# Graph network: convolution layers, edge attention with feed-forward, and gated GAT

A Trainium2 kernel in raw Bass, and a series of changes to it. Each change is traced through the code, then its result is given.

The kernel keeps 50 node tiles in SBUF and visits the edges in 52 turns of 16 slots. For each slot, GpSimd gathers 128 table rows into `ring` through indices in `idx_now`, TensorE multiplies them with a one-hot matrix into PSUM, and VectorE adds the result to the node tile in `ACC`. Dense layers run tile by tile: TensorE turns a tile, ScalarE evacuates it, TensorE multiplies, and VectorE writes the result, which SP stores where it becomes the next gather table. Attention and GAT passes weigh the rows or the one-hots first, and the layer norms with a gain work through the scratch tile `mid`. Counting semaphores such as `sums_ready`, `idx_copied`, `d_post` and `y_ready` order the engines, and `Steps` numbers VectorE's own dependent instructions.

## The inputs

The reference program's inputs, by name, type and shape:

~~~text
x: float32 [6250, 256]
src: int32 [100000]
dst: int32 [100000]
L0_gnn_W1: float32 [256, 128]
L0_gnn_b1: float32 [128]
L0_gnn_W2: float32 [128, 64]
L0_gnn_b2: float32 [64]
L0_gnn_W3: float32 [64, 32]
L0_gnn_b3: float32 [32]
L0_gnn_W4: float32 [32, 64]
L0_gnn_b4: float32 [64]
L0_gnn_W5: float32 [64, 128]
L0_gnn_b5: float32 [128]
L0_gnn_W6: float32 [128, 256]
L0_gnn_b6: float32 [256]
L1_gnn_W: float32 [256, 256]
L1_gnn_b: float32 [256]
L2_gnn_Wq: float32 [256, 256]
L2_gnn_Wk: float32 [256, 256]
L2_gnn_Wv: float32 [256, 256]
L2_gnn_Wo_w: float32 [256, 256]
L2_gnn_Wo_b: float32 [256]
L2_gnn_ln1_g: float32 [256]
L2_gnn_ln1_b: float32 [256]
L2_gnn_ln2_g: float32 [256]
L2_gnn_ln2_b: float32 [256]
L2_gnn_ffn_w1: float32 [256, 512]
L2_gnn_ffn_b1: float32 [512]
L2_gnn_ffn_w2: float32 [512, 256]
L2_gnn_ffn_b2: float32 [256]
L3_gnn_W: float32 [256, 256]
L3_gnn_att_src: float32 [256]
L3_gnn_att_dst: float32 [256]
L3_gnn_bias: float32 [256]
L3_gnn_W_ih: float32 [1024, 256]
L3_gnn_W_hh: float32 [1024, 256]
~~~

## The kernel

This version passes the check below. Parts that the changes do not touch are left out, as marked.

~~~python
from contextlib import ExitStack
import concourse.bass as bass
from concourse import mybir
F32 = mybir.dt.float32
I32 = mybir.dt.int32
BF16 = mybir.dt.bfloat16
ALU = mybir.AluOpType
ACT = mybir.ActivationFunctionType
AX = mybir.AxisListType
DVE = mybir.EngineType.DVE
PE = mybir.EngineType.PE
ds = bass.ds
P = 128
N = 6250
E = 100000
D = 256
TILES = -(-N // P)
TP = TILES + TILES % 2
NP = TP * P
CHUNKS = -(-E // P)
U = 16
HALF = U // 2
TURNS = -(-(CHUNKS + TILES - 1) // U)
VISITS = TURNS * U
VT = -(-(VISITS + U) // P) * P
VB = VT // P
CROWS = CHUNKS + 2
NO_NODE = 1 << 20
HEADS = 8
HD = D // HEADS
EC, EP = 800, 125
SUM_BANKS = 4
SBANK = 4
BIAS_W = {"L0_gnn_b1": 128, "L0_gnn_b2": 64, "L0_gnn_b3": 32, "L0_gnn_b4": 64, "L0_gnn_b5": 128,
          "L0_gnn_b6": 256, "L1_gnn_b": 256, "L2_gnn_Wo_b": 256, "L2_gnn_ln1_g": 256, "L2_gnn_ln1_b": 256,
          "L2_gnn_ln2_g": 256, "L2_gnn_ln2_b": 256, "L2_gnn_ffn_b2": 256, "L3_gnn_bias": 256}
EPS = 1e-5
class Steps:
    def __init__(self, eng, sem):
        self.eng, self.sem, self.base, self.n, self.i, self.per = eng, sem, 0, 0, None, 0
    def link(self, ins):
        ins.then_inc(self.sem, 1)
        self.n += 1
        self.eng.wait_ge(self.sem, self.base + self.n if self.i is None else self.i * self.per + (self.base + self.n))
    def enter(self, i, per):
        self.base += self.n
        self.i, self.per, self.n = i, per, 0
    def leave(self, turns):
        assert self.n == self.per, (self.n, self.per)
        self.base += self.per * turns
        self.n, self.i = 0, None
def build_program(nc, a, out, last_stage=99):
    ctx = ExitStack()
    with ctx:
        def sb(name, shape, dt=F32):
            return ctx.enter_context(nc.sbuf_tensor(name, shape, dt))
        def sem(name):
            return ctx.enter_context(nc.semaphore(name))
        X = sb("X", [P, TP * D])
        ACC = sb("ACC", [P, TP * (D + HEADS)])
        S = sb("S", [P, (VISITS + HALF) * HEADS])
        ring = sb("ring", [P, U, D + HEADS])
        idx_tab = sb("idx_tab", [P, VT], I32)
# ... lines 64 to 102 left out
        def accv(lo, n, dt=F32, p=P):
            v = ACC[0:p, lo:lo + n]
            return v if dt == F32 else v.bitcast(dt)
# ... lines 106 to 150 left out
        bank = [ctx.enter_context(nc.psum_tensor(f"bank{i}", [P, 512], F32)) for i in range(8)]
        edges_d = nc.dram_tensor("edges_d", (CROWS, 2 * P), I32).ap()
        widths = [128, 64, 32, 32, 64, 128, 256]
        tables = [nc.dram_tensor(f"table{p}", (NP, w), F32).ap() for p, w in enumerate(widths)]
        k_table = nc.dram_tensor("k_table", (NP, D), F32).ap()
        v_table = nc.dram_tensor("v_table", (NP, D), F32).ap()
        xp_table = nc.dram_tensor("xp_table", (NP, D), F32).ap()
        hi_rows = nc.dram_tensor("hi_rows", (VT, P), BF16).ap()
        AW = D + HEADS
        GW = D + 1
        accoff = [0, 0, 0, 0, 1600, 4800, 0]
        def acc_tile(p, t):
            return ACC[:, ds(t * widths[p] + accoff[p], widths[p])]
# ... lines 164 to 309 left out
        def setup_tensor(pe):
# ... lines 311 to 317 left out
            for n, (_, src) in enumerate(nat_blocks):
                if n >= 2:
                    pe.wait_ge(weight_copied, n - 1)
                pe.transpose(bank[n % 2][:, 0:P], src, ident[:, 0:P]).then_inc(weight_turned, 1)
            for db in range(2):
                for k in range(2):
# ... lines 324 to 335 left out
            pe.matmul(bank[3][0:TILES, 0:P], zero_b[:, 0:TILES], zero_b, start=False, stop=True,
                      skip_group_check=True).then_inc(setup_pe, 1)
            pe.wait_ge(setup_dve, 2)
            pe.transpose(bank[4][:, 0:TILES], hist, ident[0:TILES, 0:TILES]).then_inc(setup_pe, 1)
            pe.matmul(bank[5][0:TILES - 1, 0:1], tri[0:TILES, 0:TILES - 1], small[0:TILES, 20:21], start=True,
                      stop=True).then_inc(setup_pe, 1)
            pe.wait_ge(setup_dve, 4)
            for k in range(VB):
# ... lines 344 to 363 left out
        def setup_scalar(act):
            act.sem_inc(d_evac, 2)
            act.sem_inc(ot_copied, 2)
            act.sem_inc(src_copied, 2)
            act.sem_inc(h_done, 2)
            act.sem_inc(gates_ready, 2)
            for n, (dst, _) in enumerate(nat_blocks):
                act.wait_ge(weight_turned, n + 1)
                act.copy(dst, bank[n % 2][:, 0:P]).then_inc(weight_copied, 1)
            act.wait_ge(weight_turned, len(nat_blocks) + 1)
            act.copy(L3T[:, :, D:D + 2], bank[2][:, 0:4].rearrange("p (b k) -> p b k", b=2)).then_inc(weight_copied, 1)
        roots = [0, 0]
        def inverse_root(v, st, x, tmp, n):
# ... lines 377 to 385 left out
        def take_root(act, x, tmp):
            roots[1] += 1
            act.wait_ge(root_asked, roots[1])
            act.activation(tmp, x, ACT.Sqrt).then_inc(root_taken, 1)
        def setup_vector(v, st):
# ... lines 391 to 394 left out
            v.sem_inc(weights_minus, 2)
            v.memset(S[:, VISITS * HEADS:], 0.0).then_inc(tail_set, 1)
            v.wait_ge(consts_set, 8)
            st.link(v.tensor_copy(viota, viota_i))
# ... lines 399 to 445 left out
            st.link(v.tensor_scalar(hi_i_rows, edge_i[:, :, 0:P], 7, None, ALU.arith_shift_right))
            v.tensor_copy(hi_b_rows, hi_i_rows).then_inc(hi_rows_set, 1)
            for k in range(VB):
                v.wait_ge(setup_pe, 5 + 2 * k + 1)
                v.tensor_copy(idx_tab[:, k * P:(k + 1) * P], bank[2 * (k % 2)][:, 0:P]).then_inc(setup_dve, 1)
                v.wait_ge(setup_pe, 5 + 2 * k + 2)
                v.tensor_tensor(dloc[:, k * P:(k + 1) * P], bank[2 * (k % 2) + 1][:, 0:P], dnext[:, k * P:(k + 1) * P],
                                ALU.subtract).then_inc(setup_dve, 1)
            v.wait_ge(setup_dve, 6 + 2 * VB)
            v.wait_ge(setup_pe, 6 + 2 * VB)
            st.link(v.tensor_scalar(small[:, 25:26], small[:, 17:18], float(P - 1), None, ALU.is_equal))
            for k in range(2):
                st.link(v.tensor_tensor(dnext[:, k * h:(k + 1) * h], bank[4 + k][:, 0:h], dloc[:, k * h:(k + 1) * h],
                                        ALU.not_equal))
            st.link(v.tensor_scalar(dnext, dnext, small[:, 25:26], None, ALU.max))
            st.link(v.tensor_scalar(dlast[:, :], dloc[:, :], 1.0, None, ALU.add))
            st.link(v.tensor_tensor(dlast[:, :], dlast[:, :], dnext, ALU.mult))
            st.link(v.tensor_scalar(dlast[:, :], dlast[:, :], -1.0, None, ALU.add))
        def gather_rows(pool, g, table, w, used, base, stored, stored_sem=table_out):
            with pool.Fori(0, TURNS) as i:
                for h in range(2):
                    pool.wait_ge(used, i * U + (base + h * HALF + HALF))
                    pool.tensor_copy(idx_now[:, h * HALF:(h + 1) * HALF],
                                     idx_tab[:, ds(i * U + h * HALF, HALF)]).then_inc(idx_copied, 1)
                    pool.wait_ge(idx_copied, i * 2 + (g * 2 * TURNS + h + 1))
                    pool.wait_ge(stored_sem, stored)
                    pool.sem_inc(gathers_asked, 1)
                    for j in range(h * HALF, (h + 1) * HALF):
                        nc.gpsimd.indirect_dma_start(ring[:, j, 0:w], None, table,
                                                     bass.IndirectOffsetOnAxis(idx_now[:, j:j + 1], 0)
                                                     ).then_inc(rows_in[j], 16)
        def load_tiles(eng, regs, i, lo, n):
            eng.load(regs[0:n], tile_of[0:1, ds(i * U + lo, n)])
            return [eng.snap(r, min_val=0, max_val=TILES - 1) for r in regs[0:n]]
        def sum_tensor(pe, p, g, m, oh_base):
            w = widths[p]
            with pe.Fori(0, TURNS) as i:
                for j in range(U):
                    pe.wait_ge(rows_in[j], i * 16 + 16 * (g * TURNS + 1))
                    pe.wait_ge(onehot_ready, i * U + (oh_base + j + 1))
                    pe.wait_ge(sums_added, i * U + (m * VISITS + j + 1))
                    pe.matmul(bank[SBANK + j % SUM_BANKS][:, 0:w], onehot[:, j, :], ring[:, j, 0:w], start=True,
                              stop=True).then_inc(sums_ready, 1)
        def build_onehot(v, i, j, ahead, table=None):
            v.tensor_scalar(onehot[:, (j + ahead) % U, :], iota[:, :], (dloc if table is None else table)[:, ds(i * U + j + ahead, 1)],
                            None, ALU.is_equal).then_inc(onehot_ready, 1)
        def sum_vector(v, p, m, regs):
# ... lines 493 to 495 left out
            with v.Fori(0, TURNS) as i:
                tile = load_tiles(v, regs, i, 0, U)
                for j in range(U):
                    build_onehot(v, i, j, HALF)
                    v.wait_ge(sums_ready, i * U + (U + m * VISITS + j + 1))
                    v.wait_ge(sums_added, i * U + (SUM_BANKS + m * VISITS + j))
                    acc = acc_tile(p, tile[j])
                    v.tensor_tensor(acc, acc, bank[SBANK + j % SUM_BANKS][:, 0:w], ALU.add).then_inc(sums_added, 1)
        def by_pairs(eng, body, st=None, per=0):
            with eng.Fori(0, TP // 2 - 1) as i:
                if st is not None:
                    st.enter(i, per)
                body(i * 2, False)
                if st is not None:
                    st.leave(TP // 2 - 1)
            body(TP - 2, True)
# ... lines 512 to 521 left out
        def dense_tensor(pe, q, w_in, weights, w_out, read_out=None):
# ... lines 523 to 541 left out
            by_pairs(pe, body)
        def bring(eng, q, src, w, given=None, base=0):
            with eng.Fori(0, TP // 2) as i:
                for u in range(2):
                    eng.wait_ge(d_turned, i * 2 + (q * TP + u + 1))
                    if given is not None:
                        eng.wait_ge(given, i * 2 + (base + u + 1))
                    eng.tensor_copy(pre[:, u, 0:w], src(i * 2 + u)).then_inc(d_pre, 1)
        def evacuate(act, q, w_in, func, t, u):
            kb = -(-w_in // P)
            kw = min(w_in, P)
            act.wait_ge(d_turned, t + (q * TP + 3))
            act.activation(turned[0:kw, u, 0:kb, :], bank[u][0:kw, 0:kb * P].rearrange("p (k n) -> p k n", k=kb),
                           func).then_inc(d_evac, 1)
        def dense_scalar(act, q, w_in, func):
            with act.Fori(0, TP // 2) as i:
                for u in range(2):
                    act.wait_ge(d_product, i * 2 + (q * TP + u + 1))
                    evacuate(act, q, w_in, func, i * 2 + u, u)
        def table_sync(sp, done, base, table, w, off, sem_out):
            with sp.Fori(0, TP // 2) as i:
                sp.wait_ge(done, i * 2 + (base + 2))
                sp.dma_start(table[ds(i * 2 * P, 2 * P), :].rearrange("(t p) d -> p t d", p=P),
                             ACC[:, ds(i * 2 * w + off, 2 * w)].rearrange("p (t d) -> p t d", t=2)).then_inc(sem_out, 16)
        def acc_of(p):
            return lambda t: acc_tile(p, t)
        def x_of(t):
            return X[:, ds(t * D, D)]
        def col(tab, t, w=1):
            return tab[:, ds(t * w, w)]
        def norm_factors(v, st):
            even, odd = moments[:, :, 1], moments[:, :, 4]
            st.link(v.tensor_tensor(mean[:, :], even, odd, ALU.add))
            st.link(v.tensor_scalar(mean[:, :], mean[:, :], 0.5, None, ALU.mult))
            st.link(v.tensor_tensor(root[:, :], even, mean[:, :], ALU.subtract))
            st.link(v.tensor_tensor(root[:, :], root[:, :], root[:, :], ALU.mult))
            st.link(v.tensor_tensor(rstd[:, :], moments[:, :, 2], moments[:, :, 5], ALU.add))
            st.link(v.scalar_tensor_tensor(out=rstd[:, :], in0=rstd[:, :], scalar=1.0 / D, in1=root[:, :],
                                           op0=ALU.mult, op1=ALU.add))
            st.link(v.tensor_scalar(rstd[:, :], rstd[:, :], EPS, None, ALU.add))
            inverse_root(v, st, rstd[:, :], root[:, :], TP)
            st.link(v.scalar_tensor_tensor(out=shift[:, :], in0=mean[:, :], scalar=-1.0, in1=rstd[:, :],
                                           op0=ALU.mult, op1=ALU.mult))
        def after(v, st, q, per, post, pre_=None):
            def body(t, last):
                for u in range(2):
                    if pre_ is not None and not last:
                        v.wait_ge(d_turned, t + (q * TP + u + 3))
                        pre_(t + (u + 2), u)
                    v.wait_ge(d_product, t + (q * TP + u + 3))
                    post(t + u, u)
            if pre_ is not None:
                v.wait_ge(d_turned, q * TP + 2)
                pre_(0, 0)
                pre_(1, 1)
            by_pairs(v, body, st, per)
        def scaled_layer_in(v, p, bname):
            w = widths[p]
            def f(t, u):
                v.scalar_tensor_tensor(out=pre[:, u, 0:w], in0=acc_tile(p, t), scalar=col(dis, t), in1=bias[bname][:, :],
                                       op0=ALU.mult, op1=ALU.add).then_inc(d_pre, 1)
            return f
        def product_scaled(v, p):
            def f(t, u):
                v.tensor_scalar(acc_tile(p, t), bank[2 + u][:, 0:widths[p]], col(dis, t), None, ALU.mult).then_inc(d_post, 1)
            return f
        def product_biased(v, st, p, bname):
            w = widths[p]
            def f(t, u):
                st.link(v.scalar_tensor_tensor(out=mid[:, u, 0:w], in0=bank[2 + u][:, 0:w], scalar=col(dis, t),
                                               in1=bias[bname][:, :], op0=ALU.mult, op1=ALU.add))
                v.tensor_scalar(acc_tile(p, t), mid[:, u, 0:w], 0.0, col(dis, t), ALU.max, ALU.mult).then_inc(d_post, 1)
            return f
        def residual_in(v, st, bname, relu):
            def f(t, u):
                st.link(v.scalar_tensor_tensor(out=mid[:, u, :], in0=bank[2 + u][:, 0:D], scalar=col(dis, t),
                                               in1=bias[bname][:, :], op0=ALU.mult, op1=ALU.add))
                if relu:
                    st.link(v.tensor_scalar(mid[:, u, :], mid[:, u, :], 0.0, None, ALU.max))
                st.link(v.tensor_tensor(x_of(t), mid[:, u, :], x_of(t), ALU.add))
                v.bn_stats(col(moments[:, :, :].rearrange("p t s -> p (t s)"), t, 6), x_of(t)).then_inc(d_post, 1)
            return f
        def norm_x(v, st, q):
            v.wait_ge(d_post, q * TP + 2)
            norm_factors(v, st)
            with v.Fori(0, TP // 2) as i:
                for u in range(2):
                    t = i * 2 + u
                    v.tensor_scalar(x_of(t), x_of(t), col(rstd, t), col(shift, t), ALU.mult, ALU.add).then_inc(x_ready, 1)
        def scale_rows(act, p, sem_done):
            with act.Fori(0, TP // 2) as i:
                for u in range(2):
                    t = i * 2 + u
                    act.wait_ge(x_ready, t + 1)
                    act.activation(acc_tile(p, t), x_of(t), ACT.Copy, scale=col(dis, t)).then_inc(sem_done, 1)
# ... lines 637 to 646 left out
        OH_SUM = VISITS + HALF
        OH_TWO = VISITS + U
        OT_PASS = 2 * (2 * TURNS + 1)
        h3_done = sem("h3_done")
        t7_done = sem("t7_done")
        def turn_onehots(pe, i, h, o, r, hh):
            for q in range(2):
                pe.wait_ge(onehot_ready, i * U + (o + h * HALF + 4 * q + 4))
                pe.wait_ge(ot_copied, i * 4 + (r * OT_PASS + 2 * h + q + 1))
                for c in range(4):
                    t = pe.transpose(bank[q][:, c * P:(c + 1) * P], onehot[:, hh * HALF + 4 * q + c, :], ident[:, 0:P])
                t.then_inc(ot_turned, 1)
        def copy_turned(act, i, h, r, m, hh):
            for q in range(2):
                act.wait_ge(ot_turned, i * 4 + (r * OT_PASS + 2 * h + q + 1))
                act.wait_ge(sums_ready, i * U + (m * VISITS + h * HALF + HALF))
                act.copy(onehotT[:, hh, 4 * q:4 * q + 4, :], bank[q][:, :].rearrange("p (c n) -> p c n", c=4)
                         ).then_inc(ot_copied, 1)
# ... lines 665 to 676 left out
        def score_scalar(act, r, m):
            copy_turned(act, 0, 0, r, m, 0)
            with act.Fori(0, TURNS) as i:
                for h in range(2):
                    copy_turned(act, i, h + 1, r, m, 1 - h)
# ... lines 682 to 695 left out
        def running_max(v, st, run_, dst_, tmp_):
            k = 1
            while k < P:
                st.link(v.tensor_tensor(tmp_[:, :, k:P], dst_[:, :, k:P], dst_[:, :, 0:P - k], ALU.is_equal))
                st.link(v.tensor_tensor(tmp_[:, :, k:P], tmp_[:, :, k:P], run_[:, :, 0:P - k], ALU.mult))
                st.link(v.tensor_tensor(run_[:, :, k:P], run_[:, :, k:P], tmp_[:, :, k:P], ALU.max))
                k *= 2
        def blocks(x):
            return x.rearrange("p (b n) -> p b n", n=P)
        GROUP = 4 * P // HEADS
        GROUPS = VISITS // GROUP
# ... lines 707 to 727 left out
        def segment_pool(pool):
            pool.wait_ge(scores_done, VISITS)
            with pool.Fori(0, GROUPS) as g:
                pool.wait_ge(hs_turned, g + 1)
                pool.tensor_copy(st_d.rearrange("p (v h) -> p v h", h=HEADS),
                                 dloc[:, ds(g * GROUP, GROUP)].unsqueeze(2).to_broadcast([P, GROUP, HEADS])
                                 ).then_inc(hs_d, 1)
# ... lines 735 to 742 left out
        def sweep_tensor(pe, o, s, w, src):
            with pe.Fori(0, TURNS) as i:
                for h in range(2):
                    pe.wait_ge(sweep_max, i * U + (s * VISITS + h * HALF + HALF))
                    for j in range(HALF):
                        pe.wait_ge(onehot_ready, i * U + (o + h * HALF + j + 1))
# ... lines 749 to 751 left out
        def sweep_vector(v, s, w, dst, regs):
# ... lines 753 to 758 left out
            with v.Fori(0, TURNS) as i:
                tile = load_tiles(v, regs, i, 0, U)
                for h in range(2):
# ... lines 762 to 764 left out
                    for j in range(HALF):
                        v.wait_ge(sweep_max, i * U + (U + s * VISITS + h * HALF + j - 3))
                        m = part[j % 4][:, ds(tile[h * HALF + j] * w, w)]
                        v.tensor_tensor(m, m, bank[h][:, j * w:(j + 1) * w], ALU.max).then_inc(sweep_max, 1)
        def join_parts(v, st, s, w, dst):
            v.wait_ge(sweep_max, U + (s + 1) * VISITS)
            for k in range(3):
                st.link(v.tensor_tensor(dst[:, 0:TP * w], dst[:, 0:TP * w],
                                        ringf[:, 2560 + k * TP * HEADS:2560 + k * TP * HEADS + TP * w], ALU.max))
        EXPAND_AT, MINUS_AT = 2, 6
# ... lines 775 to 792 left out
        def attention_main(pe, i, h, j):
            k = h * HALF + j
            pe.wait_ge(rows_used, i * U + (U + VISITS + k + 1))
            pe.wait_ge(sums_added, i * U + (7 * VISITS + k + 1))
            s = bank[SBANK + j % SUM_BANKS]
            pe.matmul(s[:, 0:AW], onehot[:, k, :], ring[:, k, :], start=True, stop=True).then_inc(sums_ready, 1)
        def gat_main(pe, i, h, j):
            k = h * HALF + j
            pe.wait_ge(rows_in[k], i * 16 + 16 * (9 * TURNS + 1))
            pe.wait_ge(scaled_ready, i * U + (k + 1))
            pe.wait_ge(sums_added, i * U + (8 * VISITS + k + 1))
            s = bank[SBANK + j % SUM_BANKS]
            scaled = message[:, j % 4, 0:P]
            pe.matmul(s[:, 0:GW], scaled, ring[:, k, 0:GW], start=True, stop=True).then_inc(sums_ready, 1)
        def weighted_scalar(act, r, m, b):
            def exps(i, h, hh):
# ... lines 809 to 821 left out
        def attention_minus(v, st, i, h, hh):
            v.wait_ge(expand_ready, i * 2 + (h + 1))
            x = minus[:, hh, :]
            st.link(v.tensor_tensor(x, S[:, ds(i * (U * HEADS) + h * HALF * HEADS, HALF * HEADS)],
                                    bank[2 + hh][:, 0:HALF * HEADS], ALU.subtract))
            v.tensor_scalar(x, x, 0.0, None, ALU.min).then_inc(weights_minus, 1)
# ... lines 828 to 835 left out
        def weighted_vector(v, st, b, m, aw, minus_, steps, prepare, regs):
# ... lines 837 to 839 left out
            with v.Fori(0, TURNS) as i:
                st.enter(i, 2 * steps)
                tile = load_tiles(v, regs, i, 0, U)
                def add(k):
                    v.wait_ge(sums_ready, i * U + (U + m * VISITS + k + 1))
                    v.wait_ge(sums_added, i * U + (SUM_BANKS + (7 + b) * VISITS + k))
                    acc = ACC[:, ds(tile[k] * aw, aw)]
                    v.tensor_tensor(acc, acc, bank[SBANK + k % SUM_BANKS][:, 0:aw], ALU.add).then_inc(sums_added, 1)
                    build_onehot(v, i, k, U)
# ... lines 849 to 859 left out
        def weigh_rows(v, i, h, j):
            k = h * HALF + j
            v.wait_ge(rows_in[k], i * 16 + 16 * (8 * TURNS + 1))
            rows = ring[:, k, 0:D].rearrange("p (h d) -> p h d", h=HEADS)
            v.tensor_tensor(rows, rows, ring[:, k, D:AW].unsqueeze(2).to_broadcast([P, HEADS, HD]),
                            ALU.mult).then_inc(rows_used, 1)
        def weigh_onehot(v, i, h, j):
            k = h * HALF + j
            v.tensor_scalar(message[:, j % 4, 0:P], onehot[:, k, :], weight[:, h, j:j + 1], None, ALU.mult
                            ).then_inc(scaled_ready, 1)
        SCALE = float(HD) ** -0.5
# ... lines 871 to 880 left out
        def kv_sync(sp, q):
            for u in range(2):
                sp.sem_inc(kv_out[u], 32)
            with sp.Fori(0, TP // 2) as i:
                for u in range(2):
                    sp.wait_ge(d_post, i * 2 + (q * TP + u + 3))
                    for k, table in enumerate((k_table, v_table)):
                        sp.dma_start(table[ds(i * 2 * P + u * P, P), :], kv_stage[:, k, u, :]).then_inc(kv_out[u], 16)
        def y_of(t):
            return ACC[:, ds(t * D, D)]
        moments_f = moments[:, :, :].rearrange("p t s -> p (t s)")
        def attention_out(v, st, q):
            v.wait_ge(weights_ready, 2 * TURNS + 1)
            def heads_in(t, u):
                rec = small[:, 32 + 8 * u:40 + 8 * u]
                st.link(v.tensor_scalar(rec, ACC[:, ds(t * AW + D, HEADS)], 1e-8, None, ALU.add))
                st.link(v.reciprocal(rec, rec))
                v.tensor_tensor(pre[:, u, :].rearrange("p (h d) -> p h d", h=HEADS),
                                ACC[:, ds(t * AW, D)].rearrange("p (h d) -> p h d", h=HEADS),
                                rec.unsqueeze(2).to_broadcast([P, HEADS, HD]), ALU.mult).then_inc(d_pre, 1)
            def residual(t, u):
                st.link(v.tensor_tensor(mid[:, u, :], bank[2 + u][:, 0:D], bias["L2_gnn_Wo_b"][:, :], ALU.add))
                v.tensor_tensor(y_of(t), mid[:, u, :], x_of(t), ALU.add).then_inc(y_ready, 1)
                v.wait_ge(y_ready, t + 1)
                v.bn_stats(col(moments_f, t, 6), y_of(t)).then_inc(d_post, 1)
            after(v, st, q, 6, residual, heads_in)
        def norm_gain(v, st, t, u, src, gain, offset):
            st.link(v.tensor_scalar(mid[:, u, :], src, col(rstd, t), col(shift, t), ALU.mult, ALU.add))
            st.link(v.tensor_tensor(mid[:, u, :], mid[:, u, :], gain, ALU.mult))
        def norm_y(v, st, q):
            v.wait_ge(d_post, q * TP + 2)
            norm_factors(v, st)
            with v.Fori(0, TP // 2) as i:
                st.enter(i, 4)
                for u in range(2):
                    t = i * 2 + u
                    norm_gain(v, st, t, u, y_of(t), bias["L2_gnn_ln1_g"][:, :], None)
                    v.tensor_tensor(y_of(t), mid[:, u, :], bias["L2_gnn_ln1_b"][:, :], ALU.add).then_inc(y_ready, 1)
                st.leave(TP // 2)
        def ffn_tensor(pe, q):
            def first(t, u):
                pe.wait_ge(d_evac, t + (q * TP + 3))
                pe.wait_ge(h_done, t + 1)
                for f in range(4):
                    for k in range(2):
                        m = pe.matmul(bank[2 + u][:, f * P:(f + 1) * P], fw1[:, k, f * P:(f + 1) * P],
                                      turned[:, u, k, :], start=(k == 0), stop=(k == 1))
                m.then_inc(h_product, 1)
            def second(t, u):
                pe.wait_ge(h_done, t + 3)
                pe.wait_ge(d_post, t + (q * TP + 1))
                for f in range(4):
                    m = pe.matmul(bank[4 + u][:, 0:D], hidden[:, u, f, :], fw2[:, f, :], start=(f == 0), stop=(f == 3))
                m.then_inc(d_product, 1)
            def body(t, last):
                for u in range(2):
                    if not last:
                        dense_turn(pe, q, D, t + (u + 2), u)
                    if not (last and u):
                        first(t + (u + 1), 1 - u)
                    second(t + u, u)
            pe.wait_ge(ffn_in, 32)
            pe.wait_ge(d_post, q * TP + 2)
            dense_turn(pe, q, D, 0, 0)
            dense_turn(pe, q, D, 1, 1)
            first(0, 0)
            by_pairs(pe, body)
        def ffn_scalar(act, q):
            def gelu(t, u):
                act.wait_ge(h_product, t + 1)
                act.wait_ge(d_product, t + (q * TP + 1))
                for f in range(4):
                    m = act.activation(hidden[:, u, f, :], bank[2 + u][:, f * P:(f + 1) * P], ACT.Gelu,
                                       bias=fb1[:, f:f + 1])
                m.then_inc(h_done, 1)
            def body(t, last):
                for u in range(2):
                    if not last:
                        act.wait_ge(h_product, t + (u + 1))
                        evacuate(act, q, D, ACT.Copy, t + (u + 2), u)
                    if not (last and u):
                        gelu(t + (u + 1), 1 - u)
            act.wait_ge(d_product, q * TP + 2)
            evacuate(act, q, D, ACT.Copy, 0, 0)
            evacuate(act, q, D, ACT.Copy, 1, 1)
            gelu(0, 0)
            by_pairs(act, body)
        def ffn_vector(v, st, q):
            with v.Fori(0, TP // 2) as i:
                st.enter(i, 4)
                for u in range(2):
                    t = i * 2 + u
                    v.wait_ge(d_product, i * 2 + (q * TP + u + 3))
                    st.link(v.tensor_tensor(mid[:, u, :], bank[4 + u][:, 0:D], bias["L2_gnn_ffn_b2"][:, :], ALU.add))
                    st.link(v.tensor_tensor(y_of(t), mid[:, u, :], y_of(t), ALU.add))
                    v.bn_stats(col(moments_f, t, 6), y_of(t)).then_inc(d_post, 1)
                st.leave(TP // 2)
        def block_residual(v, st, q):
            v.wait_ge(d_post, q * TP + 2)
            norm_factors(v, st)
            with v.Fori(0, TP // 2) as i:
                st.enter(i, 8)
                for u in range(2):
                    t = i * 2 + u
                    norm_gain(v, st, t, u, y_of(t), bias["L2_gnn_ln2_g"][:, :], None)
                    st.link(v.tensor_tensor(mid[:, u, :], mid[:, u, :], bias["L2_gnn_ln2_b"][:, :], ALU.add))
                    st.link(v.tensor_tensor(x_of(t), mid[:, u, :], x_of(t), ALU.add))
                    v.bn_stats(col(moments_f, t, 6), x_of(t)).then_inc(y_ready, 1)
                st.leave(TP // 2)
        def xp_vector(v, q):
            with v.Fori(0, TP // 2) as i:
                for u in range(2):
                    t = i * 2 + u
                    v.wait_ge(d_product, i * 2 + (q * TP + u + 3))
                    v.tensor_copy(ACC[:, ds(t * GW, D)], bank[2 + u][:, 0:D])
                    v.tensor_copy(node_src[:, ds(t, 1)], bank[2 + u][:, D:D + 1])
                    v.tensor_copy(node_e[:, :, :].rearrange("p t k -> p (t k)")[:, ds(t * 2, 1)],
                                  bank[2 + u][:, D + 1:D + 2]).then_inc(d_post, 1)
        def xp_sync(sp, q):
            with sp.Fori(0, TP // 2) as i:
                sp.wait_ge(d_post, i * 2 + (q * TP + 4))
                sp.dma_start(xp_table[ds(i * 2 * P, 2 * P), :].rearrange("(t p) d -> p t d", p=P),
                             ACC[:, ds(i * 2 * GW, 2 * GW)].rearrange("p (t d) -> p t d", t=2)[:, :, 0:D]).then_inc(xp_out, 16)
        GQ = U // 4
        def sources_sync(sp):
            sp.sem_inc(tile_onehot_built, 2)
            with sp.Fori(0, TURNS // 2) as i:
                for b in range(2):
                    sp.wait_ge(tile_onehot_built, i * 2 + (b + 1))
                    sp.dma_start(src_hi[:, b, :], hi_rows[ds(i * 2 * U + b * U, U), :].rearrange("(o v) e -> o (v e)", o=1)
                                 .to_broadcast([TP, U * P])).then_inc(hi_in[b], 16)
# ... lines 1012 to 1048 left out
        def sources_scalar(act):
            with act.Fori(0, TURNS) as i:
                for h in range(2):
                    act.wait_ge(src_taken, i * U + (U + HALF * (h + 1)))
                    act.copy(asrc[:, ds(i * U + h * HALF, HALF)], src_now[:, h * HALF:(h + 1) * HALF]).then_inc(src_copied, 1)
        def least_tensor(pe):
            pe.wait_ge(src_up, 1)
            pe.transpose(bank[0][0:TP, 0:P], node_src[:, :], ident[:, 0:P]).then_inc(src_turned, 1)
            pe.wait_ge(least_step, 1)
            pe.transpose(bank[2][0:1, 0:P], small[:, 50:51], ident[:, 0:P]).then_inc(least_turned, 1)
            pe.wait_ge(least_step, 2)
            pe.matmul(bank[3][:, 0:1], ones[0:1, :], small[0:1, 51:52], start=True, stop=True).then_inc(least_turned, 1)
        L3_GROUPS = [(0, 4), (4, VB - 4)]
        def gat_segment_tensor(pe):
# ... lines 1063 to 1075 left out
        def gat_segment_scalar(act):
            for g, (b0, nb) in enumerate(L3_GROUPS):
                act.wait_ge(hs_turned, GROUPS + g + 2)
                act.copy(run[:, 0:nb * P], bank[0][:, 0:nb * P]).then_inc(hs_run, 1)
                act.wait_ge(hs_back, GROUPS + g + 1)
                act.copy(run_src[:, b0 * P:(b0 + nb) * P], bank[2][:, 0:nb * P]).then_inc(hs_out, 1)
        def gat_segment_vector(v, st):
            for g, (b0, nb) in enumerate(L3_GROUPS):
                v.wait_ge(hs_run, GROUPS + g + 1)
                st.link(v.tensor_copy(run_dst[:, 0:nb * P], bank[1][:, 0:nb * P]))
                running_max(v, st, blocks(run[:, 0:nb * P]), blocks(run_dst[:, 0:nb * P]), blocks(run_tmp[:, 0:nb * P]))
                v.tensor_copy(small[:, 30:31], run[:, 0:1]).then_inc(hs_done, 1)
# ... lines 1088 to 1104 left out
        def gat_maxima_after(v, st):
# ... lines 1106 to 1118 left out
            with v.Fori(0, TP) as t:
                v.tensor_scalar(ACC[:, ds(t * GW, D)], ACC[:, ds(t * GW, D)], node_self[:, ds(t, 1)], None, ALU.mult)
                v.tensor_copy(ACC[:, ds(t * GW + D, 1)], node_self[:, ds(t, 1)]).then_inc(acc_zero, 1)
        def gru_pairs(eng, body, st=None, per=0):
            with eng.Fori(0, TP // 2 - 2) as i:
                if st is not None:
# ... lines 1125 to 1129 left out
        def gru_vector(v, st, q):
            def rows_in_(t, u):
                rec = small[:, 32 + u:33 + u]
                v.wait_ge(d_turned, t + (q * TP + 1))
                st.link(v.reciprocal(rec, ACC[:, ds(t * GW + D, 1)]))
                v.scalar_tensor_tensor(out=pre[:, u, :], in0=ACC[:, ds(t * GW, D)], scalar=rec,
                                       in1=bias["L3_gnn_bias"][:, :], op0=ALU.mult, op1=ALU.add).then_inc(d_pre, 1)
            def cell(t, u):
                v.wait_ge(gates_ready, t + 3)
                v.tensor_tensor(mid[:, u, :], gates[:, u, 0, :], gates[:, u, 1, :], ALU.mult).then_inc(cell_ready, 1)
            def output(t, u):
                v.wait_ge(cell_tanh, t + 1)
                st.link(v.tensor_tensor(mid[:, u, :], gates[:, u, 2, :], gates[:, u, 0, :], ALU.mult))
                st.link(v.tensor_tensor(x_of(t), mid[:, u, :], x_of(t), ALU.add))
                v.bn_stats(col(moments_f, t, 6), x_of(t)).then_inc(d_post, 1)
            def body(t, u):
                rows_in_(t + 2, u)
                cell(t, u)
                output(t + -1, 1 - u)
# ... lines 1149 to 1159 left out
        def gru_scalar(act, q):
            def turn(t, u):
                act.wait_ge(d_product, t + (q * TP + 1))
                evacuate(act, q, D, ACT.Tanh, t, u)
            def gate(t, u):
                act.wait_ge(d_product, t + (q * TP + 3))
                act.wait_ge(d_post, t + (q * TP + 1))
                act.activation(gates[:, u, 1, :], bank[2 + u][:, D:2 * D], ACT.Tanh)
                act.activation(gates[:, u, 0, :], bank[2 + u][:, 0:D], ACT.Sigmoid)
                act.activation(gates[:, u, 2, :], bank[4 + u][:, 0:D], ACT.Sigmoid).then_inc(gates_ready, 1)
            def cell(t, u):
                act.wait_ge(cell_ready, t + 1)
                act.activation(gates[:, u, 0, :], mid[:, u, :], ACT.Tanh).then_inc(cell_tanh, 1)
            def body(t, u):
                turn(t + 1, 1 - u)
                gate(t, u)
                cell(t + -1, 1 - u)
# ... lines 1177 to 1186 left out
        def _(sp):
# ... lines 1188 to 1194 left out
                sp.dma_start(Wqkv[:, n], a[name].rearrange("(k p) n -> p k n", p=P)).then_inc(qkv_in, 16)
            kv_sync(sp, 7)
            sp.wait_ge(sums_added, SUM_BANKS + 8 * VISITS)
            sp.dma_start(fw1, a["L2_gnn_ffn_w1"].rearrange("(k p) n -> p k n", p=P)).then_inc(ffn_in, 16)
            sp.dma_start(fw2, a["L2_gnn_ffn_w2"].rearrange("(k p) n -> p k n", p=P)).then_inc(ffn_in, 16)
            xp_sync(sp, 10)
            sources_sync(sp)
            sp.wait_ge(x_ready, 4 * TP)
            sp.dma_start(out[0:(N // P) * P, :].rearrange("(t p) d -> p t d", p=P),
                         X[:, 0:(N // P) * D].rearrange("p (t d) -> p t d", d=D)).then_inc(out_done, 16)
            sp.dma_start(out[(N // P) * P:N, :], X[0:N % P, (TILES - 1) * D:TILES * D]).then_inc(out_done, 16)
            sp.wait_ge(out_done, 32)
        @block.gpsimd
        def _(pool):
            setup_pool(pool)
            pool.wait_ge(x_in, 32)
            bring(pool, 0, x_of, D)
            for p in range(7):
                gather_rows(pool, p, tables[p], widths[p], sums_ready, p * VISITS, 16 * (TP // 2) * (p + 1))
                if p >= 3:
                    pool.wait_ge(sums_added, SUM_BANKS + (p + 1) * VISITS)
                    bring(pool, p, acc_of(p), widths[p])
            bring(pool, 7, x_of, D, x_ready, TP)
            stored = 32 + 32 * (TP // 2)
            pool.wait_ge(kv_out[1], stored)
            gather_rows(pool, 7, k_table, D, rows_used, 0, stored, kv_out[0])
            segment_pool(pool)
            pool.wait_ge(hs_out, GROUPS)
            pool.wait_ge(parts_joined, 1)
            gather_rows(pool, 8, v_table, D, sums_ready, 8 * VISITS, stored, kv_out[0])
            bring(pool, 9, y_of, D, y_ready, TP)
            bring(pool, 10, x_of, D, x_ready, 2 * TP)
            sources_pool(pool)
            pool.wait_ge(hs_out, GROUPS + len(L3_GROUPS))
            pool.wait_ge(parts_joined, 2)
            gather_rows(pool, 9, xp_table, D, sums_ready, 9 * VISITS, 16 * (TP // 2), xp_out)
        @block.tensor
# ... lines 1232 to 1263 left out
            dense_tensor(pe, 8, 256, [lambda k: Wo[:, k, :]], 256)
            ffn_tensor(pe, 9)
            dense_tensor(pe, 10, 256, [lambda k: L3T[:, k, :]], 258)
            least_tensor(pe)
            sources_tensor(pe)
            gat_segment_tensor(pe)
            pe.wait_ge(hs_out, GROUPS + len(L3_GROUPS))
            sweep_tensor(pe, o, 1, 1, run_src)
            o += OH_SUM
            pe.wait_ge(acc_zero, 1 + TP)
            weighted_tensor(pe, o, 2, 1, 2, node_e[:, :, :].rearrange("p t k -> p (t k)"), regs, gat_main)
            dense_tensor(pe, 11, 256, [lambda k, n=n: WihT[:, k, n * D:(n + 1) * D] for n in range(3)], 256,
                         gates_ready)
        @block.scalar
        def _(act):
            setup_scalar(act)
            take_root(act, dis[:, 0:TILES], root[:, 0:TILES])
            dense_scalar(act, 0, D, ACT.Copy)
            dense_scalar(act, 1, 128, ACT.Relu)
            dense_scalar(act, 2, 64, ACT.Relu)
            dense_scalar(act, 3, 32, ACT.Copy)
            dense_scalar(act, 4, 64, ACT.Copy)
            dense_scalar(act, 5, 128, ACT.Copy)
            take_root(act, rstd[:, :], root[:, :])
            scale_rows(act, 6, t7_done)
            dense_scalar(act, 6, 256, ACT.Copy)
            take_root(act, rstd[:, :], root[:, :])
            dense_scalar(act, 7, 256, ACT.Copy)
            score_scalar(act, 0, 7)
            segment_scalar(act)
            weighted_scalar(act, 1, 8, 0)
            dense_scalar(act, 8, 256, ACT.Copy)
            take_root(act, rstd[:, :], root[:, :])
            ffn_scalar(act, 9)
            take_root(act, rstd[:, :], root[:, :])
            take_root(act, rstd[:, :], root[:, :])
            dense_scalar(act, 10, 256, ACT.Copy)
            sources_scalar(act)
            gat_segment_scalar(act)
            act.wait_ge(self_ready, 1)
            act.activation(node_self, node_self, ACT.Exp).then_inc(self_ready, 1)
            weighted_scalar(act, 2, 9, 1)
            gru_scalar(act, 11)
            take_root(act, rstd[:, :], root[:, :])
        @block.vector
        def _(v):
# ... lines 1310 to 1345 left out
            block_residual(v, st, 10)
            v.wait_ge(y_ready, 3 * TP)
            norm_x(v, st, 10)
            xp_vector(v, 10)
# ... lines 1350 to 1359 left out
_INS = ['x', 'src', 'dst', 'L0_gnn_W1', 'L0_gnn_b1', 'L0_gnn_W2', 'L0_gnn_b2', 'L0_gnn_W3', 'L0_gnn_b3',
# ... lines 1361 to 1364 left out
def kernel(**inputs):
# ... lines 1366 to 1371 left out
    for name in _INS:
        x = _np.ascontiguousarray(inputs[name])
        arrays[f"in_{name}_dram"] = x
        args[name] = nc.dram_tensor(f"in_{name}_dram", x.shape, _mybir.dt.from_np(x.dtype), kind="ExternalInput").ap()
    out = nc.dram_tensor("out_0_dram", (N, D), F32, kind="ExternalOutput").ap()
# ... lines 1377 to 1380 left out
~~~

## The check

Each version is built for the chip and then run in the instruction-level simulator with its race detector on. The run must end, and the outputs must be finite and agree with the reference within bounds. A version can fail by a data race (a PSUM bank conflict among them), a semaphore race, a deadlock, NaN or inf, wrong values, a read of memory that it has not written, or a refusal by the build. The simulator fills memory that was never written with NaN and refuses most reads of bytes that still belong to an earlier tile.

## Change 1, to the kernel above

~~~diff
--- before.py
+++ after.py
@@ -461,14 +461,21 @@
             st.link(v.tensor_scalar(dlast[:, :], dloc[:, :], 1.0, None, ALU.add))
             st.link(v.tensor_tensor(dlast[:, :], dlast[:, :], dnext, ALU.mult))
             st.link(v.tensor_scalar(dlast[:, :], dlast[:, :], -1.0, None, ALU.add))
-        def gather_rows(pool, g, table, w, used, base, stored, stored_sem=table_out):
+        def copy_indices(eng, i, h, used, base, on_scalar=False):
+            eng.wait_ge(used, i * U + (base + h * HALF + HALF))
+            copy = eng.copy if on_scalar else eng.tensor_copy
+            copy(idx_now[:, h * HALF:(h + 1) * HALF], idx_tab[:, ds(i * U + h * HALF, HALF)]).then_inc(idx_copied, 1)
+        def indices_scalar(act, used, base):
+            with act.Fori(0, TURNS) as i:
+                for h in range(2):
+                    copy_indices(act, i, h, used, base, True)
+        def gather_rows(pool, g, table, w, used, base, stored, stored_sem=table_out, own_indices=True):
+            pool.wait_ge(stored_sem, stored)
             with pool.Fori(0, TURNS) as i:
                 for h in range(2):
-                    pool.wait_ge(used, i * U + (base + h * HALF + HALF))
-                    pool.tensor_copy(idx_now[:, h * HALF:(h + 1) * HALF],
-                                     idx_tab[:, ds(i * U + h * HALF, HALF)]).then_inc(idx_copied, 1)
+                    if own_indices:
+                        copy_indices(pool, i, h, used, base)
                     pool.wait_ge(idx_copied, i * 2 + (g * 2 * TURNS + h + 1))
-                    pool.wait_ge(stored_sem, stored)
                     pool.sem_inc(gathers_asked, 1)
                     for j in range(h * HALF, (h + 1) * HALF):
                         nc.gpsimd.indirect_dma_start(ring[:, j, 0:w], None, table,
~~~

The index copy of gather_rows moves into copy_indices, an uncalled indices_scalar and an own_indices flag are added, and the wait on stored_sem moves ahead of the loop. Two things are to be checked: whether stored_sem can reach stored before gather_rows makes its first copy into idx_now, and whether idx_copied still rises once per half turn, after the wait on used that frees that half.

For tables 0 to 6, `table_sync` adds 16 to `table_out` for each of 25 tile pairs, 400 a table, and gather `p` asks for `16 * (TP // 2) * (p + 1)`. Pool feeds layers 0 and 3 to 6 through `bring`: `bring(pool, 0, x_of, D)` precedes the loop, and each later `bring(pool, p, ...)` ends its iteration, ahead of gather `p + 1`; layers 1 and 2 have no `bring` to wait for. For gathers 7 and 8, `kv_sync` takes `kv_out[0]` to 32 + 25 * 2 * 16 = 832, which is `stored`; for gather 9, `xp_sync` reaches 400, fed by the earlier `bring(pool, 10, ...)`. Before the move, Pool met this wait after one index copy and a wait for that copy, still ahead of `gathers_asked`, so the stores lose no input. `stored` names neither `i` nor `h`, so one wait serves all 104 half turns.

All ten calls take `own_indices=True`. `copy_indices` waits for `used` at `i * U + (base + h * HALF + HALF)`, then its `tensor_copy` adds one to `idx_copied`. Gather `g` awaits 104g + 2i + h + 1, the number of exactly that copy.

Verdict: it passes the check.

Result: the version passed the check.

## Change 2, on top of change 1

~~~diff
--- before.py
+++ after.py
@@ -42,6 +42,12 @@
         ins.then_inc(self.sem, 1)
         self.n += 1
         self.eng.wait_ge(self.sem, self.base + self.n if self.i is None else self.i * self.per + (self.base + self.n))
+    def mark(self, ins):
+        ins.then_inc(self.sem, 1)
+        self.n += 1
+        return self.n
+    def reached(self, n):
+        self.eng.wait_ge(self.sem, self.base + n if self.i is None else self.i * self.per + (self.base + n))
     def enter(self, i, per):
         self.base += self.n
         self.i, self.per, self.n = i, per, 0
@@ -461,14 +467,14 @@
             st.link(v.tensor_scalar(dlast[:, :], dloc[:, :], 1.0, None, ALU.add))
             st.link(v.tensor_tensor(dlast[:, :], dlast[:, :], dnext, ALU.mult))
             st.link(v.tensor_scalar(dlast[:, :], dlast[:, :], -1.0, None, ALU.add))
-        def copy_indices(eng, i, h, used, base, on_scalar=False):
+        def copy_indices(eng, i, h, used, base):
             eng.wait_ge(used, i * U + (base + h * HALF + HALF))
-            copy = eng.copy if on_scalar else eng.tensor_copy
+            copy = eng.copy if eng is nc.scalar else eng.tensor_copy
             copy(idx_now[:, h * HALF:(h + 1) * HALF], idx_tab[:, ds(i * U + h * HALF, HALF)]).then_inc(idx_copied, 1)
         def indices_scalar(act, used, base):
             with act.Fori(0, TURNS) as i:
                 for h in range(2):
-                    copy_indices(act, i, h, used, base, True)
+                    copy_indices(act, i, h, used, base)
         def gather_rows(pool, g, table, w, used, base, stored, stored_sem=table_out, own_indices=True):
             pool.wait_ge(stored_sem, stored)
             with pool.Fori(0, TURNS) as i:
@@ -911,18 +917,22 @@
                 v.wait_ge(y_ready, t + 1)
                 v.bn_stats(col(moments_f, t, 6), y_of(t)).then_inc(d_post, 1)
             after(v, st, q, 6, residual, heads_in)
-        def norm_gain(v, st, t, u, src, gain, offset):
-            st.link(v.tensor_scalar(mid[:, u, :], src, col(rstd, t), col(shift, t), ALU.mult, ALU.add))
-            st.link(v.tensor_tensor(mid[:, u, :], mid[:, u, :], gain, ALU.mult))
+        def norm_gain(v, st, i, src, gain):
+            marks = [st.mark(v.tensor_scalar(mid[:, u, :], src(i * 2 + u), col(rstd, i * 2 + u), col(shift, i * 2 + u),
+                                             ALU.mult, ALU.add)) for u in range(2)]
+            for u in range(2):
+                st.reached(marks[u])
+                marks[u] = st.mark(v.tensor_tensor(mid[:, u, :], mid[:, u, :], gain, ALU.mult))
+            return marks
         def norm_y(v, st, q):
             v.wait_ge(d_post, q * TP + 2)
             norm_factors(v, st)
             with v.Fori(0, TP // 2) as i:
                 st.enter(i, 4)
-                for u in range(2):
-                    t = i * 2 + u
-                    norm_gain(v, st, t, u, y_of(t), bias["L2_gnn_ln1_g"][:, :], None)
-                    v.tensor_tensor(y_of(t), mid[:, u, :], bias["L2_gnn_ln1_b"][:, :], ALU.add).then_inc(y_ready, 1)
+                marks = norm_gain(v, st, i, y_of, bias["L2_gnn_ln1_g"][:, :])
+                for u in range(2):
+                    st.reached(marks[u])
+                    v.tensor_tensor(y_of(i * 2 + u), mid[:, u, :], bias["L2_gnn_ln1_b"][:, :], ALU.add).then_inc(y_ready, 1)
                 st.leave(TP // 2)
         def ffn_tensor(pe, q):
             def first(t, u):
@@ -987,12 +997,16 @@
             norm_factors(v, st)
             with v.Fori(0, TP // 2) as i:
                 st.enter(i, 8)
-                for u in range(2):
-                    t = i * 2 + u
-                    norm_gain(v, st, t, u, y_of(t), bias["L2_gnn_ln2_g"][:, :], None)
-                    st.link(v.tensor_tensor(mid[:, u, :], mid[:, u, :], bias["L2_gnn_ln2_b"][:, :], ALU.add))
-                    st.link(v.tensor_tensor(x_of(t), mid[:, u, :], x_of(t), ALU.add))
-                    v.bn_stats(col(moments_f, t, 6), x_of(t)).then_inc(y_ready, 1)
+                marks = norm_gain(v, st, i, y_of, bias["L2_gnn_ln2_g"][:, :])
+                for u in range(2):
+                    st.reached(marks[u])
+                    marks[u] = st.mark(v.tensor_tensor(mid[:, u, :], mid[:, u, :], bias["L2_gnn_ln2_b"][:, :], ALU.add))
+                for u in range(2):
+                    st.reached(marks[u])
+                    marks[u] = st.mark(v.tensor_tensor(x_of(i * 2 + u), mid[:, u, :], x_of(i * 2 + u), ALU.add))
+                for u in range(2):
+                    st.reached(marks[u])
+                    v.bn_stats(col(moments_f, i * 2 + u, 6), x_of(i * 2 + u)).then_inc(y_ready, 1)
                 st.leave(TP // 2)
         def xp_vector(v, q):
             with v.Fori(0, TP // 2) as i:
@@ -1217,7 +1231,8 @@
             pool.wait_ge(x_in, 32)
             bring(pool, 0, x_of, D)
             for p in range(7):
-                gather_rows(pool, p, tables[p], widths[p], sums_ready, p * VISITS, 16 * (TP // 2) * (p + 1))
+                gather_rows(pool, p, tables[p], widths[p], sums_ready, p * VISITS, 16 * (TP // 2) * (p + 1),
+                            own_indices=False)
                 if p >= 3:
                     pool.wait_ge(sums_added, SUM_BANKS + (p + 1) * VISITS)
                     bring(pool, p, acc_of(p), widths[p])
@@ -1286,13 +1301,20 @@
             setup_scalar(act)
             take_root(act, dis[:, 0:TILES], root[:, 0:TILES])
             dense_scalar(act, 0, D, ACT.Copy)
+            indices_scalar(act, sums_ready, 0)
             dense_scalar(act, 1, 128, ACT.Relu)
+            indices_scalar(act, sums_ready, VISITS)
             dense_scalar(act, 2, 64, ACT.Relu)
+            indices_scalar(act, sums_ready, 2 * VISITS)
+            indices_scalar(act, sums_ready, 3 * VISITS)
             dense_scalar(act, 3, 32, ACT.Copy)
+            indices_scalar(act, sums_ready, 4 * VISITS)
             dense_scalar(act, 4, 64, ACT.Copy)
+            indices_scalar(act, sums_ready, 5 * VISITS)
             dense_scalar(act, 5, 128, ACT.Copy)
             take_root(act, rstd[:, :], root[:, :])
             scale_rows(act, 6, t7_done)
+            indices_scalar(act, sums_ready, 6 * VISITS)
             dense_scalar(act, 6, 256, ACT.Copy)
             take_root(act, rstd[:, :], root[:, :])
             dense_scalar(act, 7, 256, ACT.Copy)
~~~

The scalar engine takes over the index copies of the first seven gathers, and norm_y and block_residual interleave two tiles through mark and reached, with copy_indices choosing its call by engine. Two things are to be checked: whether every read of mid in norm_y has finished before mid is next written, and whether `eng is nc.scalar` holds for the engine that indices_scalar passes.

A turn of `norm_y` issues two `tensor_scalar` writes of `mid`, two gain multiplies, then for u = 0 and 1 the add that reads `mid[:, u, :]`. The first four are marked; the adds raise `y_ready`. The turn's last wait is `st.reached(marks[1])`, for the u = 1 multiply, which was issued before the u = 0 add and says nothing about it. Turn 1 opens with a `tensor_scalar` into `mid[:, 0, :]` with no wait in front, so it is unordered against turn 0's add reading those bytes.

The same gap after turn 24, where `ffn_vector` writes `mid`, is a second fault, met 24 turns later. The Trainium skill's VectorE page reports stale reads of just-written data between consecutive ops, which one intervening op removes; it reports none for a write after a read, and here the u = 1 add intervenes, so the rule shown broken is the detector's.

`act` is the argument of the body under `@block.scalar`; `gather_rows` uses `pool` and `nc.gpsimd` for one engine, which suggests that the block's argument is the engine object and that the test holds. Then `eng.copy` copies the same columns and adds one to `idx_copied`. The race is on `mid`.

Verdict: it fails with a data race.

Result: the version failed with a data race.

~~~text
RaceCondition: Single-core race (core 0)
WRITE(ring) without proper synchronization with prior op READ(ring) which is DVE instruction #20565, but this WRITE is only synchronized with DVE instructions through #20564.
Prior Instruction I-10585 : DVE TensorTensor wait:S[vec]>=R[DVE_tmp_10582] out=[dt.float32@ACC_set:R[DVE_tmp_10549][[13200, 128], [1, 256]]] in=[dt.float32@ring_set+1536:[[4224, 128], [1, 256]], dt.float32@bc_L2_gnn_ln1_b_set:[[256, 128], [1, 256]]] op=AluOpType.add  update:S[y_ready]++1
[cut]
~~~

## Change 3, on top of change 1

~~~diff
--- before.py
+++ after.py
@@ -42,6 +42,12 @@
         ins.then_inc(self.sem, 1)
         self.n += 1
         self.eng.wait_ge(self.sem, self.base + self.n if self.i is None else self.i * self.per + (self.base + self.n))
+    def mark(self, ins):
+        ins.then_inc(self.sem, 1)
+        self.n += 1
+        return self.n
+    def reached(self, n):
+        self.eng.wait_ge(self.sem, self.base + n if self.i is None else self.i * self.per + (self.base + n))
     def enter(self, i, per):
         self.base += self.n
         self.i, self.per, self.n = i, per, 0
@@ -911,18 +917,23 @@
                 v.wait_ge(y_ready, t + 1)
                 v.bn_stats(col(moments_f, t, 6), y_of(t)).then_inc(d_post, 1)
             after(v, st, q, 6, residual, heads_in)
-        def norm_gain(v, st, t, u, src, gain, offset):
-            st.link(v.tensor_scalar(mid[:, u, :], src, col(rstd, t), col(shift, t), ALU.mult, ALU.add))
-            st.link(v.tensor_tensor(mid[:, u, :], mid[:, u, :], gain, ALU.mult))
+        def norm_gain(v, st, i, src, gain):
+            marks = [st.mark(v.tensor_scalar(mid[:, u, :], src(i * 2 + u), col(rstd, i * 2 + u), col(shift, i * 2 + u),
+                                             ALU.mult, ALU.add)) for u in range(2)]
+            for u in range(2):
+                st.reached(marks[u])
+                marks[u] = st.mark(v.tensor_tensor(mid[:, u, :], mid[:, u, :], gain, ALU.mult))
+            return marks
         def norm_y(v, st, q):
             v.wait_ge(d_post, q * TP + 2)
             norm_factors(v, st)
             with v.Fori(0, TP // 2) as i:
                 st.enter(i, 4)
-                for u in range(2):
-                    t = i * 2 + u
-                    norm_gain(v, st, t, u, y_of(t), bias["L2_gnn_ln1_g"][:, :], None)
-                    v.tensor_tensor(y_of(t), mid[:, u, :], bias["L2_gnn_ln1_b"][:, :], ALU.add).then_inc(y_ready, 1)
+                v.wait_ge(y_ready, i * 2 + TP)
+                marks = norm_gain(v, st, i, y_of, bias["L2_gnn_ln1_g"][:, :])
+                for u in range(2):
+                    st.reached(marks[u])
+                    v.tensor_tensor(y_of(i * 2 + u), mid[:, u, :], bias["L2_gnn_ln1_b"][:, :], ALU.add).then_inc(y_ready, 1)
                 st.leave(TP // 2)
         def ffn_tensor(pe, q):
             def first(t, u):
@@ -987,12 +998,16 @@
             norm_factors(v, st)
             with v.Fori(0, TP // 2) as i:
                 st.enter(i, 8)
-                for u in range(2):
-                    t = i * 2 + u
-                    norm_gain(v, st, t, u, y_of(t), bias["L2_gnn_ln2_g"][:, :], None)
-                    st.link(v.tensor_tensor(mid[:, u, :], mid[:, u, :], bias["L2_gnn_ln2_b"][:, :], ALU.add))
-                    st.link(v.tensor_tensor(x_of(t), mid[:, u, :], x_of(t), ALU.add))
-                    v.bn_stats(col(moments_f, t, 6), x_of(t)).then_inc(y_ready, 1)
+                marks = norm_gain(v, st, i, y_of, bias["L2_gnn_ln2_g"][:, :])
+                for u in range(2):
+                    st.reached(marks[u])
+                    marks[u] = st.mark(v.tensor_tensor(mid[:, u, :], mid[:, u, :], bias["L2_gnn_ln2_b"][:, :], ALU.add))
+                for u in range(2):
+                    st.reached(marks[u])
+                    marks[u] = st.mark(v.tensor_tensor(x_of(i * 2 + u), mid[:, u, :], x_of(i * 2 + u), ALU.add))
+                for u in range(2):
+                    st.reached(marks[u])
+                    v.bn_stats(col(moments_f, i * 2 + u, 6), x_of(i * 2 + u)).then_inc(y_ready, 1)
                 st.leave(TP // 2)
         def xp_vector(v, q):
             with v.Fori(0, TP // 2) as i:
@@ -1217,7 +1232,8 @@
             pool.wait_ge(x_in, 32)
             bring(pool, 0, x_of, D)
             for p in range(7):
-                gather_rows(pool, p, tables[p], widths[p], sums_ready, p * VISITS, 16 * (TP // 2) * (p + 1))
+                gather_rows(pool, p, tables[p], widths[p], sums_ready, p * VISITS, 16 * (TP // 2) * (p + 1),
+                            own_indices=False)
                 if p >= 3:
                     pool.wait_ge(sums_added, SUM_BANKS + (p + 1) * VISITS)
                     bring(pool, p, acc_of(p), widths[p])
@@ -1286,13 +1302,20 @@
             setup_scalar(act)
             take_root(act, dis[:, 0:TILES], root[:, 0:TILES])
             dense_scalar(act, 0, D, ACT.Copy)
+            indices_scalar(act, sums_ready, 0)
             dense_scalar(act, 1, 128, ACT.Relu)
+            indices_scalar(act, sums_ready, VISITS)
             dense_scalar(act, 2, 64, ACT.Relu)
+            indices_scalar(act, sums_ready, 2 * VISITS)
+            indices_scalar(act, sums_ready, 3 * VISITS)
             dense_scalar(act, 3, 32, ACT.Copy)
+            indices_scalar(act, sums_ready, 4 * VISITS)
             dense_scalar(act, 4, 64, ACT.Copy)
+            indices_scalar(act, sums_ready, 5 * VISITS)
             dense_scalar(act, 5, 128, ACT.Copy)
             take_root(act, rstd[:, :], root[:, :])
             scale_rows(act, 6, t7_done)
+            indices_scalar(act, sums_ready, 6 * VISITS)
             dense_scalar(act, 6, 256, ACT.Copy)
             take_root(act, rstd[:, :], root[:, :])
             dense_scalar(act, 7, 256, ACT.Copy)
~~~

The scalar engine takes over the index copies of the first seven gathers, and norm_y and block_residual interleave two tiles, with a wait on y_ready opening each turn of norm_y. Two things are to be checked: whether norm_y's last reads of mid have finished before ffn_vector writes mid, and whether each indices_scalar call stands where the scalar engine can reach it without a circular wait.

`y_ready` gets 50 from `residual` in `attention_out` and two per turn of `norm_y`. `v.wait_ge(y_ready, i * 2 + TP)` asks for 50 + 2i, so both adds of turn i - 1 have read `mid` before `norm_gain` rewrites it. Turn 24's adds make the counts 99 and 100, and no turn follows. Its last wait, `st.reached(marks[1])`, is for the u = 1 multiply, issued before the u = 0 add. `ffn_vector` then waits for `d_product` at 9 * 50 + 3 = 453, the product of tile 0. Behind it, `bring(pool, 9, y_of, D, y_ready, TP)` asks for 51 to 53, the adds of tiles 0 to 2, since `ffn_tensor` turns tile 2 before `second` multiplies for tile 0 and raises `d_product`. The add of tile 48 stays uncovered.

Past gather 0's first turn, each scalar index copy waits for matmuls one turn back, whose gathers already have indices. For tables 0 to 2 the call follows `dense_scalar` p, a step in making table p. For tables 3 to 6 the call precedes `dense_scalar` p, whose `bring` follows gather p in Pool's program. No circle arises there.

The fault is at the first place: `ffn_vector`'s first `tensor_tensor` writes `mid[:, 0, :]` while nothing awaited shows tile 48's add has finished reading it, a data race.

Verdict: it fails with a data race.

Result: the version failed with a data race.

~~~text
RaceCondition: Single-core race (core 0)
WRITE(ring) without proper synchronization with prior op READ(ring) which is DVE instruction #20709, but this WRITE is only synchronized with DVE instructions through #20708.
Prior Instruction I-10588 : DVE TensorTensor wait:S[vec]>=R[DVE_tmp_10585] out=[dt.float32@ACC_set:R[DVE_tmp_10552][[13200, 128], [1, 256]]] in=[dt.float32@ring_set+1536:[[4224, 128], [1, 256]], dt.float32@bc_L2_gnn_ln1_b_set:[[256, 128], [1, 256]]] op=AluOpType.add  update:S[y_ready]++1
Current Instruction I-10605 : DVE TensorTensor wait:S[d_product]>=R[DVE_tmp_10602] out=[dt.float32@ring_set+1536:[[4224, 128], [1, 256]]] in=[dt.float32@bank4_set:[[512, 128], [1, 256]], dt.float32@bc_L2_gnn_ffn_b2_set:[[256, 128], [1, 256]]] op=AluOpType.add  update:S[vec]++1
~~~
